# A change to a kernel

A Trainium2 kernel in Tile. Each change is traced through the code before it is run; then its result is given, and at the end why.

## The inputs

From the reference program:

~~~python
kernel_name = 'mk_conv_seq_d2_conv_nchw512_f4ee38'
~~~

The reference program's inputs, by name, type and shape:

~~~text
x: float32 [8, 512, 32, 32]
L0_conv_gn_weight: float32 [512]
L0_conv_gn_bias: float32 [512]
L0_conv_w_qkv: float32 [1536, 512]
L0_conv_b_qkv: float32 [1536]
L0_conv_w_proj: float32 [512, 512]
L0_conv_b_proj: float32 [512]
L1_conv_gamma: float32 [512]
L1_conv_beta: float32 [512]
L1_conv_q_w: float32 [512, 512]
L1_conv_q_b: float32 [512]
L1_conv_k_w: float32 [512, 512]
L1_conv_k_b: float32 [512]
L1_conv_v_w: float32 [512, 512]
L1_conv_v_b: float32 [512]
L1_conv_p_w: float32 [512, 512]
L1_conv_p_b: float32 [512]
~~~

## The kernel

This version passes the check below. Parts that the changes do not touch are left out, as marked.

~~~python
from contextlib import ExitStack
import concourse.bass as bass
import concourse.tile as tile
from concourse import mybir
from concourse.bass import ds, ts
from concourse.masks import make_identity
from concourse._compat import with_exitstack
F32 = mybir.dt.float32
I32 = mybir.dt.int32
AF = mybir.ActivationFunctionType
ALU = mybir.AluOpType
AX = mybir.AxisListType
P = 128
EPS = 1e-5
ORDER = (1, 5, 2, 6, 7, 3, 4)
NBIG = 32
RECIPROCALS_MIN, RECIPROCALS_MAX = 1e-20, 1e20
PARAMS = ["gn_w0", "gn_b0", "bq0", "bk0", "bv0", "bp0", "gn_w1", "gn_b1", "bq1", "bk1", "bv1", "bp1"]
@with_exitstack
def two_attention_blocks_kernel(
    ctx: ExitStack,
    tc: tile.TileContext,
# ... lines 23 to 27 left out
):
    nc = tc.nc
    B, C, T = x.shape
    KC = C // P
    HT = T // 2
    NS = T // P
    const = ctx.enter_context(tc.tile_pool(name="const", bufs=1))
    small = ctx.enter_context(tc.tile_pool(name="small", bufs=3))
    par = const.tile([P, 4 * len(PARAMS)], F32, name="par")
    nc.scalar.dma_start(par, params)
    gm = const.tile([P, 2, P], F32, name="gm")
    nc.scalar.dma_start(gm, gmat.rearrange("l p m -> p l m"))
    ident = const.tile([P, P], F32, name="ident")
    make_identity(nc, ident)
    ones = const.tile([P, P], F32, name="ones")
    nc.vector.memset(ones, 1.0)
    mhalf = const.tile([P, KC], F32, name="mhalf")
    nc.vector.memset(mhalf, -0.5)
    low_recs = const.tile([P, 2, P], F32, name="low_recs")
    nc.vector.memset(low_recs, 1.0)
    all_recs = const.tile([P, 2, P], F32, name="all_recs")
    nc.gpsimd.memset(all_recs, 0.0)
    def matmul(*args, **kw):
        tc.keep_in_program_order(nc.tensor.matmul(*args, **kw))
    def transpose(*args):
        tc.keep_in_program_order(nc.tensor.transpose(*args))
    def pcols(name):
        i = 4 * PARAMS.index(name)
        return par[:, i : i + 4]
    def pcol(name, c):
        return pcols(name)[:, c : c + 1]
    ubias = const.tile([P, KC], F32, name="ubias")
    obias = [const.tile([P, KC], F32, name=f"obias{i}") for i in range(2)]
    dram = ctx.enter_context(tc.tile_pool(name="dram", bufs=1, space=bass.MemoryType.DRAM))
    products = {n: dram.tile([C, C], F32, name=f"product_{n}") for n in "mz"}
    weights = {"q": w[0], "k": w[1], "v": w[2], "p": w[3], **products}
    class GroupNorm:
        def __init__(self, layer, uid, pinned=False):
            self.layer, self.uid, self.pinned = layer, uid, pinned
            self.mv = small.tile([P, KC, 2], F32, tag="mv", name=f"mv_{uid}")
            self.st = [None] * KC
        def half_stats(self, c, half, xh):
            if self.st[c] is None:
                self.st[c] = small.tile([P, 2, 6], F32, tag="bnst", bufs=8, name=f"bnst_{self.uid}_{c}")
            stats = nc.vector.bn_stats(self.st[c][:, half, :], xh)
            if self.pinned:
                tc.keep_in_program_order(stats)
        def end_stats(self, c):
            nc.vector.bn_aggr(self.mv[:, c, :], self.st[c])
        def stats(self, c, xt):
            for i in range(2):
                self.half_stats(c, i, xt[:, ts(i, HT)])
            self.end_stats(c)
        def group_mean(self, ps):
            mean, var = self.mv[:, :, 0], self.mv[:, :, 1]
            matmul(ps, gm[:, self.layer, :], mean, start=True, stop=True)
            self.gmean = small.tile([P, KC], F32, tag="gmean", name=f"gmean_{self.uid}")
            nc.vector.tensor_copy(self.gmean, ps)
            d = small.tile([P, KC], F32, tag="d", name=f"d_{self.uid}")
            nc.vector.tensor_sub(d, mean, self.gmean)
            d2 = small.tile([P, KC], F32, tag="d2", name=f"d2_{self.uid}")
            nc.vector.tensor_mul(d2, d, d)
            self.dv = small.tile([P, KC], F32, tag="dv", name=f"dv_{self.uid}")
            nc.vector.tensor_add(self.dv, d2, var)
        def affine(self, ps):
            matmul(ps, gm[:, self.layer, :], self.dv, start=True, stop=True)
            ve = small.tile([P, KC], F32, tag="ve", name=f"ve_{self.uid}")
            nc.vector.tensor_scalar(ve, ps, EPS, None, ALU.add)
            rstd = small.tile([P, KC], F32, tag="rstd", name=f"rstd_{self.uid}")
            nc.gpsimd.tensor_tensor(rstd, ve, mhalf, ALU.pow)
            self.s = small.tile([P, KC], F32, tag="s", bufs=4, name=f"s_{self.uid}")
            nc.gpsimd.tensor_tensor(self.s, rstd, pcols(f"gn_w{self.layer}"), ALU.mult)
            ms = small.tile([P, KC], F32, tag="ms", name=f"ms_{self.uid}")
            nc.gpsimd.tensor_tensor(ms, self.gmean, self.s, ALU.mult)
            self.b = small.tile([P, KC], F32, tag="b", bufs=4, name=f"b_{self.uid}")
            nc.gpsimd.tensor_tensor(self.b, pcols(f"gn_b{self.layer}"), ms, ALU.subtract)
        def apply(self, engine, dst, src, c):
            s, b = self.s[:, c : c + 1], self.b[:, c : c + 1]
            if engine is nc.scalar:
                tc.keep_in_program_order(nc.scalar.activation(dst, src, AF.Identity, bias=b, scale=s))
            else:
                engine.tensor_scalar(dst, src, s, b, ALU.mult, ALU.add)
    def left_sums(lo, hi, s124, add, sub):
        n = len(lo)
        s1, s2, s4 = ([f(j) for j in range(n)] for f in s124)
        a11, a21, a12, a22 = [l[0] for l in lo], [l[1] for l in lo], [h[0] for h in hi], [h[1] for h in hi]
        steps = [lambda j=j: add(s1[j], a21[j], a22[j]) for j in range(n)]
        steps += [lambda j=j: sub(s2[j], s1[j], a11[j]) for j in range(n)]
        steps += [lambda j=j: sub(a21[j], a11[j], a21[j]) for j in range(n)]
        steps += [lambda j=j: sub(s4[j], a12[j], s2[j]) for j in range(n)]
        return {1: a11, 2: a12, 3: s4, 4: a22, 5: s1, 6: s2, 7: a21}, steps
    def right_sums(lo, hi, t124, sub):
        n = len(lo)
        t1, t2, t4 = ([f(j) for j in range(n)] for f in t124)
        b11, b12, b21, b22 = [l[0] for l in lo], [l[1] for l in lo], [h[0] for h in hi], [h[1] for h in hi]
        steps = [lambda j=j: sub(t1[j], b12[j], b11[j]) for j in range(n)]
        steps += [lambda j=j: sub(t2[j], b22[j], t1[j]) for j in range(n)]
        steps += [lambda j=j: sub(b12[j], b22[j], b12[j]) for j in range(n)]
        steps += [lambda j=j: sub(t4[j], b21[j], t2[j]) for j in range(n)]
        return {1: b11, 2: b21, 3: b22, 4: t4, 5: t1, 6: t2, 7: b12}, steps
    def main_path(ctx):
        big = ctx.enter_context(tc.tile_pool(name="big", bufs=NBIG))
        wpool = ctx.enter_context(tc.tile_pool(name="wpool", bufs=3))
        upool = ctx.enter_context(tc.tile_pool(name="upool", bufs=1))
        rpool = ctx.enter_context(tc.tile_pool(name="rpool", bufs=2))
        rowpool = ctx.enter_context(tc.tile_pool(name="rows", bufs=3, space=bass.MemoryType.DRAM))
        spool = ctx.enter_context(tc.tile_pool(name="spill", bufs=2, space=bass.MemoryType.DRAM))
        ps_acc = ctx.enter_context(tc.tile_pool(name="ps_acc", bufs=2, space=bass.MemoryType.PSUM))
        def big_tile(name, shape=(P, T)):
            return big.tile(list(shape), F32, tag="big", name=name)
        def pair_tile(name):
            return big_tile(name, (P, 2, HT))
        def acc_tile(name):
            return ps_acc.tile([P, HT], F32, tag="acc", name=name)
        ps_pools = []
        ps_stack = ctx.enter_context(ExitStack())
        def psum_pools(stage, bufs):
            finish()
            ps_stack.close()
            ps_pools[:] = [
                ps_stack.enter_context(
                    tc.tile_pool(name=f"ps_{stage}_{n}", bufs=bufs, space=bass.MemoryType.PSUM)
                ) for n in "abc"
            ]
        def load_x(b, c, what):
            t = big_tile(f"{what}_{b}_{c}")
            nc.sync.dma_start(t, x[b, c * P : (c + 1) * P, :])
            return t
        background = []
        def run_background(n):
            for _ in range(min(n, len(background))):
                background.pop(0)()
        tail = []
        def finish():
            while tail:
                tail.pop(0)()
        def wino(uid, mm, done, middle=(6, 2, 5, 7), hooks=(), after=(), back=2):
# ... lines 165 to 167 left out
            def u_tile(what, i):
                return upool.tile([P, HT], F32, tag=f"{what}{i}", bufs=2 if what == "t" else 1, name=f"{what}{i}_{uid}")
            def upper(t, i, what):
                t[i] = u_tile(what, i)
                nc.vector.tensor_add(t[i], ps["b", i], t1[i])
            def step(p):
                n = bank[p]
                for i in range(2):
                    start = (n, i) not in ps
                    if start:
                        ps[n, i] = ps_pools["abc".index(n)].tile([P, HT], F32, tag="ps", name=f"ps{n}{i}_{uid}")
# ... lines 179 to 198 left out
            for p in middle:
                step(p)
            tail.extend([lambda: step(4), lambda: step(3), *after])
        wdram = {n: dram.tile([P, 7, 2, C // 2], F32, name=f"sums_{n}") for n in weights}
        def weight_factors(t):
            return {p: t[:, ORDER.index(p), :, :] for p in range(1, 8)}
        def prepare(n):
            t = wpool.tile([P, 7, 2, C // 2], F32, tag="w", name=f"prepare_{n}")
            half = lambda kh, mh: weights[n][ts(kh, C // 2), ts(mh, C // 2)].rearrange("(k p) m -> p k m", p=P)
            f = weight_factors(t)
            for p, kh, mh in ((1, 0, 0), (7, 0, 1), (4, 1, 1), (2, 1, 0)):
                nc.sync.dma_start(f[p], half(kh, mh))
            _, steps = left_sums(
                [(f[1], f[7])], [(f[2], f[4])], (lambda j: f[5], lambda j: f[6], lambda j: f[3]),
                lambda *a: tc.keep_in_program_order(nc.vector.tensor_add(*a)),
                lambda *a: tc.keep_in_program_order(nc.vector.tensor_sub(*a)),
            )
            return t, steps
        def keep(n, t):
            nc.sync.dma_start(wdram[n], t)
        wdram2 = {n: dram.tile([P, 7, 7, P], F32, name=f"sums2_{n}") for n in "qkm"}
        def keep2(n, t):
            u = wpool.tile([P, 4, 7, P], F32, tag="w", name=f"prepare2_{n}")
            quarter = lambda k, i: t[:, :, k, ts(i, P)]
            a11, a21, a12, a22 = quarter(0, 0), quarter(0, 1), quarter(1, 0), quarter(1, 1)
            s1, s2, s3, s4 = (u[:, i, :, :] for i in range(4))
            for dst, x, y, op in (
                (s1, a21, a22, ALU.add), (s2, s1, a11, ALU.subtract), (s3, a11, a21, ALU.subtract),
                (s4, a12, s2, ALU.subtract),
            ):
                tc.keep_in_program_order(nc.gpsimd.tensor_tensor(dst, x, y, op))
            for j, f in enumerate((a11, a12, s4, a22, s1, s2, s3)):
                nc.sync.dma_start(wdram2[n][:, :, j, :], f)
# ... lines 232 to 237 left out
        def load_weight():
            if uses:
                n = uses.pop(0)
                t = wpool.tile([P, 7 * C], F32, tag="w", name=f"w_{n[0]}_{len(uses)}")
                if isinstance(n, tuple):
                    t = t.rearrange("p (i j m) -> p i j m", i=4, j=7)
                    i = n[1]
                    t = t[:, : 4 - i]
                    nc.sync.dma_start(t, wdram2[n[0]][:, 4 * i : 4 + 3 * i])
                else:
                    t = t.rearrange("p (i k m) -> p i k m", i=7, k=2)
                    nc.sync.dma_start(t, wdram[n])
                loaded.append((n, t))
        def weight_part(n):
            name, t = loaded.pop(0)
            assert name == n
            return t
        def weight(n):
            return weight_factors(weight_part(n))
        def image_factors(h, uid, sub=nc.vector.tensor_sub):
            tiles = [pair_tile(f"t{i}_{uid}") for i in (1, 2, 4)]
            halves = lambda t: (t[:, :HT], t[:, HT:])
            return right_sums(
                [halves(t) for t in h[:2]], [halves(t) for t in h[2:]],
                [lambda j, t=t: t[:, j, :] for t in tiles], sub,
            )
        def by_channel(wf, hf, uid, done, **kw):
            def mm(p, i, ps, start):
                for k in range(2):
                    matmul(ps, wf[p][:, k, ts(i, P)], hf[p][k], start=start and k == 0, stop=k == 1, skip_group_check=True)
            wino(uid, mm, done, **kw)
        def by_token(wf, hf, name, **kw):
            out = [big_tile(f"{name}_{j}", (P, 2, C)) for j in range(NS // 2)]
            def mm(p, i, ps, start):
                for jj in range(2):
                    for k in range(2):
                        matmul(
                            ps[:, ts(jj, C // 2)], hf[p][k][:, ts(2 * i + jj, P)], wf[p][:, k, :],
                            start=start and (jj, k) == (0, 0), stop=(jj, k) == (1, 1), skip_group_check=True,
                        )
            def done(i, r, c, ps, u):
                dst = out[2 * c + i][:, :, ts(r, C // 2)]
                src = ps.rearrange("p (a b) -> p a b", a=2)
                if u is None:
                    nc.scalar.copy(dst, src)
                else:
                    nc.vector.tensor_add(dst, src, u.rearrange("p (a b) -> p a b", a=2))
            wino(name, mm, done, **kw)
            return out
        def biased(out, bias):
            def done(i, r, c, ps, u):
                oc = 2 * r + i
                dst = out[oc][:, ts(c, HT)]
                if u is None:
                    nc.scalar.activation(dst, ps, AF.Identity, bias=bias[:, oc : oc + 1])
                else:
                    nc.vector.scalar_tensor_tensor(dst, ps, bias[:, oc : oc + 1], u, ALU.add, ALU.add)
            return done
        def channel_tiles(name):
            return [big_tile(f"{name}_{c}") for c in range(KC)]
        def conv(wf, hf, bias, name, **kw):
            out = channel_tiles(name)
            by_channel(wf, hf, name, biased(out, bias), **kw)
            return out
        def inner_factors(hf, uid, pin=lambda ins: ins):
            f, steps = {}, []
            for p in ORDER:
                t = big_tile(f"inner{p}_{uid}", (P, 4, 2 * P))
                t1, t2, t3, t4 = (t[:, i, :] for i in range(4))
                b11, b12, b21, b22 = (hf[p][k][:, ts(i, 2 * P)] for k in range(2) for i in range(2))
                f[p] = {1: b11, 2: b21, 3: b22, 4: t4, 5: t1, 6: t2, 7: t3}
                def make(ops=((t1, b12, b11), (t2, b22, t1), (t3, b22, b12), (t4, b21, t2))):
                    for dst, x, y in ops:
                        pin(nc.gpsimd.tensor_tensor(dst, x, y, ALU.subtract))
                steps.append(make)
            return f, steps
        def conv2(n, f, bias, name, hooks=(), after=(), late=None):
            out = channel_tiles(name)
            hooks = list(hooks)
            def blocks(places, r, cc):
                if len(places) == 2 and places[0][0] == places[1][0] and places[0][1] < places[1][1]:
                    t = out[2 * places[0][0] + r].rearrange("p (c q n) -> p c q n", c=2, q=2)
                    return [t[:, :, cc, :]]
                return [
                    out[2 * i + r].rearrange("p (c q n) -> p c q n", c=2, q=2)[:, c : c + 1, cc, :] for i, c in places
                ]
            def add(dst, ps, x):
                n = max(len(dst), len(x))
                for i in range(n):
                    d = dst[i] if len(dst) == n else dst[0][:, i : i + 1, :]
                    nc.vector.tensor_add(d, ps[:, i : i + 1, :] if n > 1 else ps, x[i] if len(x) == n else x[0][:, i : i + 1, :])
            def more(dst, x, y, r, cc):
                (d,), (x,), (y,) = (blocks([at], r, cc) for at in (dst, x, y))
                nc.gpsimd.tensor_tensor(d, x, y, ALU.add)
            def biased_half(i, c):
                if bias is not None:
                    for r in range(2):
                        oc = 2 * i + r
                        t = out[oc][:, ts(c, HT)]
                        tc.keep_in_program_order(nc.scalar.activation(t, t, AF.Identity, bias=bias[:, oc : oc + 1]))
            def pair(s, products, y, x, final):
# ... lines 339 to 341 left out
                def bank(n):
                    ps[n] = ps_pools["abc".index(n)].tile([P, 2, 2 * P], F32, tag="ps", name=f"ps{n}_{name}_{s}")[:, :k, :]
                def keep_tmp(what, tag):
                    tmp[what] = upool.tile([P, 2, 2 * P], F32, tag=f"{tag}{s % 2}", name=f"{what}_{name}_{s}")[:, :k, :]
                    return tmp[what]
                def mm(n, j, start):
                    for i, p in enumerate(products):
                        matmul(
                            ps[n][:, i, :], w[:, i, j - 1, :], f[p][j], start=start and i == 0, stop=True, skip_group_check=True
                        )
                def step(j):
                    if j == 1:
                        bank("a")
                        mm("a", 1, True)
                        bank("b")
                        nc.scalar.copy(ps["b"], ps["a"])
                    elif j == 6:
# ... lines 359 to 361 left out
                        else:
                            add([keep_tmp("u2", "u")], ps["b"], blocks(x, 0, 1))
                            extra(0, 1, True, False)
                    elif j == 2:
                        mm("a", 2, False)
# ... lines 367 to 369 left out
                        else:
                            add(blocks(y, 0, 0), ps["a"], blocks(x, 0, 0))
                            extra(0, 0, True, True)
                    elif j == 5:
                        bank("c")
                        mm("c", 5, True)
                        if x is None:
                            nc.scalar.copy(keep_tmp("c5", "w"), ps["c"])
                        else:
                            add([keep_tmp("c5", "w")], ps["c"], blocks(x, 1, 1))
                            extra(1, 1, True, False)
                    elif j == 7:
                        mm("b", 7, False)
                        add(blocks(y, 1, 1), ps["b"], [tmp["c5"]])
                        extra(1, 1, False, True)
                    elif j == 3:
                        mm("c", 3, False)
                        add(blocks(y, 0, 1), ps["c"], [tmp["u2"]])
                        extra(0, 1, False, True)
                    elif j == 4:
                        mm("b", 4, False)
# ... lines 391 to 393 left out
                        else:
                            add(blocks(y, 1, 0), ps["b"], blocks(x, 1, 0))
                            extra(1, 0, True, True)
                    run_background(1)
                def extra(r, cc, read, written):
                    if products == (7,):
                        if read:
                            more((0, 1), (0, 1), (1, 1), r, cc)
                        if written:
                            more((1, 1), (1, 0), (1, 1), r, cc)
# ... lines 404 to 407 left out
                for g in hooks.pop(0) if hooks else ():
                    g()
                tail.extend([lambda: step(3), lambda: step(4)])
                tail.extend(final)
            weights2 = [weight_part((n, 0))]
            pair(0, (1, 5), [(1, 0), (1, 1)], None, [])
            pair(1, (2, 6), [(0, 0), (0, 1)], [(1, 0), (1, 0)], [load_weight, lambda: biased_half(0, 0)])
            weights2.append(weight_part((n, 1)))
            pair(2, (7,), [(1, 0)], [(0, 1)], [lambda: biased_half(1, 1)])
            last = [lambda: biased_half(1, 0), lambda: biased_half(0, 1)]
            if late is not None:
                late += last
                last = []
            pair(3, (3, 4), [(0, 1), (1, 0)], [(0, 1), (1, 0)], [load_weight, *last, *after])
            return out
        def reciprocals(total, uid, across, queue=nc.sync):
            sums = acc_tile(f"sums_{uid}")[:, : 2 * P].rearrange("p (a b) -> p a b", a=2)
            for i in range(4):
                matmul(sums[ts(i, 32), :, :], ones[:, :32], total[:, :, ts(i, P)], start=True, stop=True)
            rc = rpool.tile([P, 2, P], F32, tag="rc", name=f"rc_{uid}")
            nc.vector.reciprocal(rc, sums)
            nc.vector.tensor_tensor(low_recs, low_recs, rc, ALU.min)
            nc.gpsimd.tensor_tensor(all_recs, all_recs, rc, ALU.add)
            rows = rowpool.tile([2, 4, P], F32, tag="rows", name=f"rows_{uid}")
# ... lines 432 to 437 left out
            else:
                r = rpool.tile([P, HT], F32, tag="r", name=f"r_{uid}")
# ... lines 440 to 443 left out
        def attention0(b, q, k, v, a, extra):
            n = 0
            for hp in range(KC):
                for tb in (0, 1) if hp < KC - 1 else (1, 0):
# ... lines 448 to 450 left out
                    for s in range(NS):
                        sc = ps_pools[n % 3].tile([P, 2, HT], F32, tag="sc", name=f"sc_{uid}_{s}")
                        n += 1
                        for j in range(2):
                            matmul(
                                sc[:, j, :], k[hp][ts(j, 64), ts(s, P)], q[hp][ts(j, 64), ts(tb, HT)],
                                start=True, stop=True,
                            )
                        e = pair_tile(f"e_{uid}_{s}")
# ... lines 460 to 462 left out
                        elif s > 1:
                            nc.vector.tensor_add(total, total, e)
                        es.append(e)
                    for f in extra.pop(0) if extra else ():
                        f()
# ... lines 468 to 486 left out
        def scores1(b, gf, hf, uid, hooks):
# ... lines 488 to 493 left out
            def part(j):
                def mm(p, i, ps, start):
                    for k in range(2):
                        matmul(
                            ps, hf[p][k][:, ts(2 * j + i, P)], gf[p][k], start=start and k == 0, stop=k == 1, skip_group_check=True
                        )
                def done(i, r, c, ps, u):
# ... lines 501 to 507 left out
                    if (r, c) == (1, 0):
                        if s == 0:
                            background.append(lambda: nc.gpsimd.tensor_copy(flat, e[0]))
                        else:
                            background.append(lambda: nc.vector.tensor_add(flat, flat, e[s]))
                    elif (r, c) == (0, 1):
                        background.append(lambda: nc.vector.tensor_add(flat, flat, e[s]))
                        if i == 1:
                            t = [pair_tile(f"t{n}_{uid}_{j}") for n in (1, 2, 4)]
                            fs, steps = right_sums(
                                [halves(e[2 * j + n]) for n in range(2)], [halves(e[4 + 2 * j + n]) for n in range(2)],
                                [lambda n, t=t: t[:, n, :] for t in t], nc.vector.tensor_sub,
                            )
                            for p in fs:
                                ef[p] += fs[p]
                            background.extend(steps)
                wino(f"sc_{uid}_{j}", mm, done, middle=(6, 2, 5, 7) if j else (2, 5, 6, 7), hooks=hooks[j])
            for j in range(2):
                part(j)
            return e, total, ef
        def values1(b, zf, ef, r, xt, uid, hooks):
            def mm(p, i, ps, start):
                for k in range(4):
                    matmul(
                        ps, zf[p][k // 2][:, k % 2, ts(i, P)], ef[p][k], start=start and k == 0, stop=k == 3, skip_group_check=True
                    )
            def done(i, row, c, ps, u):
                oc = 2 * row + i
                o = upool.tile([P, HT], F32, tag="o", bufs=2, name=f"o_{uid}_{oc}_{c}")
                if u is None:
                    nc.vector.tensor_mul(o, ps, r[:, c, :])
                else:
                    nc.vector.tensor_add(o, ps, u)
                    nc.vector.tensor_mul(o, o, r[:, c, :])
                xh = xt[oc][:, ts(c, HT)]
                nc.vector.scalar_tensor_tensor(xh, o, obias[1][:, oc : oc + 1], xh, ALU.add, ALU.add)
                nc.sync.dma_start(out[b, oc * P : (oc + 1) * P, ts(c, HT)], xh)
            wino(f"av_{uid}", mm, done, middle=(2, 5, 6, 7), hooks=hooks, back=4)
        def raw(n, i):
            ts_ = [pair_tile(f"raw{n}_{h}") for h in range(2)]
            for kc in range(KC):
                nc.sync.dma_start(ts_[kc // 2][:, kc % 2, :], w[i, ts(kc, P), :])
            return [ts_[kc // 2][:, kc % 2, :] for kc in range(KC)]
        def ps_tile(n, name):
            return acc_tile(name) if n == "acc" else ps_pools["abc".index(n)].tile([P, HT], F32, tag="ps", name=name)
        def spread(f, n):
            for i in range(n):
                f(i, nc.scalar.copy if i % 2 else nc.vector.tensor_copy)
        def natural(wt, nm, banks):
            ts_ = [pair_tile(f"nat{nm}_{h}") for h in range(2)]
            t = [ts_[o // 2][:, o % 2, :] for o in range(KC)]
            pt = [ps_tile(banks[o // 2], f"tr_w{nm}_{o}") for o in range(KC)]
            for kc in range(KC):
                for o in range(KC):
                    transpose(pt[o][:, ts(kc, P)], wt[kc][:, ts(o, P)], ident)
            spread(lambda o, copy: tc.keep_in_program_order(copy(t[o], pt[o])), KC)
            return t
        def product(lhs, rhs, nm, hooks=()):
            hooks = dict(hooks)
            ts_ = [pair_tile(f"prod{nm}_{h}") for h in range(2)]
            for ic in range(KC):
                ps = ps_tile("a", f"ps_w{nm}_{ic}")
                for kc in range(KC):
                    matmul(ps, lhs[kc][:, ts(ic, P)], rhs[kc], start=(kc == 0), stop=(kc == KC - 1))
                    if ic * KC + kc in hooks:
                        hooks[ic * KC + kc]()
                nc.scalar.copy(ts_[ic // 2][:, ic % 2, :], ps)
                if ic % 2:
                    nc.sync.dma_start(
                        products[nm][ts(ic // 2, C // 2), :].rearrange("(kc p) o -> p kc o", p=P), ts_[ic // 2]
                    )
        def bias_products(lhs):
            n = len(lhs)
            ps = acc_tile("ps_bias")
            for kc in range(KC):
                for i, (m, vec) in enumerate(lhs):
                    matmul(ps[32 * i : 32 * i + 1, :], pcol(vec, kc), m[kc], start=(kc == 0), stop=(kc == KC - 1))
            row = big_tile("bias_rows")
            rows = dram.tile([n, C], F32, name="bias_rows_dram")
            for i in range(n):
                nc.vector.tensor_copy(row[32 * i : 32 * i + 1, :C], ps[32 * i : 32 * i + 1, :])
            nc.sync.dma_start(rows, row[0 : 32 * n : 32, :C])
            cols = const.tile([P, n, KC], F32, name="bias_cols")
            for i in range(n):
                nc.sync.dma_start(cols[:, i, :], rows[i].rearrange("(c p) -> p c", p=P))
            return [cols[:, i, :] for i in range(n)]
        def prologue():
            raw_k = raw("k", 5)
            raw_q = raw("q", 4)
            h0 = [load_x(0, c, "h0") for c in range(KC)]
            first = {n: prepare(n) for n in "vqk"}
            wk = natural(raw_k, "k", ("a", "b"))
            wq = natural(raw_q, "q", ("c", "acc"))
            norm = GroupNorm(0, "0_0", pinned=True)
            for c in range(KC):
                norm.stats(c, h0[c])
            hf, steps = image_factors(h0, "h0_0")
            def normed():
                norm.affine(acc_tile("gvar_0_0")[:, :KC])
                for c in range(KC):
                    norm.apply(nc.scalar if c % 2 else nc.gpsimd, h0[c], h0[c], c)
            product(
                wq, wk, "m", {6: lambda: norm.group_mean(acc_tile("gmean_0_0")[:, :KC]), 9: normed},
            )
            raw_v = raw("v", 6)
            raw_p = raw("p", 7)
            for f in first["v"][1]:
                f()
            background.extend(steps)
            for n in "qk":
                background.extend(first[n][1])
            v = by_token(weight_factors(first["v"][0]), hf, "v0_0", middle=(2, 5, 6, 7), back=4)
            finish()
            run_background(len(background))
            keep("v", first["v"][0])
            x1 = [load_x(1, c, "x1") for c in range(KC)] if B > 1 else []
            norm1 = GroupNorm(0, "0_1")
            background.extend(lambda c=c: norm1.stats(c, x1[c]) for c in range(len(x1)))
            q = conv(weight_factors(first["q"][0]), hf, pcols("bq0"), "q0_0")
            keep2("q", first["q"][0])
            k = conv(weight_factors(first["k"][0]), hf, pcols("bk0"), "k0_0")
            finish()
            keep2("k", first["k"][0])
            norm1.group_mean(acc_tile("gmean_0_1")[:, :KC])
            raw_p0 = raw("p0", 3)
            wv = natural(raw_v, "v", "bc")
            product(wv, raw_p, "z")
            norm1.affine(acc_tile("gvar_0_1")[:, :KC])
            bias = bias_products([(wk, "bq1"), (raw_p, "bv1"), (raw_p0, "bv0")])
            later = []
            for n in "pzm":
                t, steps = prepare(n)
                later.append(steps)
                later.append([lambda n=n, t=t: keep(n, t)])
            later[1].append(load_weight)
            later.append([
                lambda: tc.keep_in_program_order(nc.vector.tensor_copy(ubias, bias[0])),
                lambda: tc.keep_in_program_order(nc.vector.tensor_add(obias[1], bias[1], pcols("bp1"))),
                lambda: tc.keep_in_program_order(nc.vector.tensor_add(obias[0], bias[2], pcols("bp0"))),
            ])
            return v, q, k, norm1, later, lambda: (keep2("m", t), load_weight())
        psum_pools("first", 2)
        v, q, k, norm0, later, more_later = prologue()
        spills = {}
        def load_again(b, c, what):
            t = big_tile(f"{what}_{b}_{c}")
            nc.sync.dma_start(t, spills[b][c])
            return t
        def all_background():
            run_background(len(background))
        def begun(load, norm, b, what):
            t = [None] * KC
            def start(c):
                t[c] = load(b, c, what)
            return (
                t, [lambda c=c: start(c) for c in range(KC)],
                [lambda c=c: norm.apply(nc.scalar, t[c], t[c], c) for c in range(KC)],
            )
        def projection(b, af, xt, hooks=()):
            norm = GroupNorm(1, f"1_{b}", pinned=True)
            stats, rest = [], []
            def residual(i, r, c, ps, u):
                oc = 2 * r + i
                xh = xt[oc][:, ts(c, HT)]
                tc.keep_in_program_order(
                    nc.vector.scalar_tensor_tensor(xh, ps, obias[0][:, oc : oc + 1], xh, ALU.add, ALU.add)
                )
                if (r, c) == (1, 1):
                    rest.append(lambda: tc.keep_in_program_order(nc.vector.tensor_add(xh, xh, u)))
                elif u is not None:
                    nc.vector.tensor_add(xh, xh, u)
                stats.append(lambda: norm.half_stats(oc, c, xh))
                if c == 1 - r:
                    stats.append(lambda: norm.end_stats(oc))
            def add_rest():
                for f in rest:
                    f()
            def store():
                spills[b] = spool.tile([KC, P, T], F32, tag="spill", name=f"spill_{b}")
                for c in range(KC):
                    nc.sync.dma_start(spills[b][c], xt[c])
            by_channel(
                weight("p"), af, f"p_{b}", residual, middle=(5, 6, 7, 2), hooks=[[], [], hooks, [], [add_rest]],
                after=[load_weight, store],
            )
            return norm, stats
        def norm_hooks(norm, uid):
            return [
                [], [all_background], [lambda: norm.group_mean(acc_tile(f"gmean_{uid}")[:, :KC])],
                [lambda: norm.affine(acc_tile(f"gvar_{uid}")[:, :KC])],
            ]
        def values(b, hf, hooks=()):
            inner, steps = inner_factors(hf, f"h0_{b}")
            background.extend(steps)
            norm = None
            if b + 1 < B:
                norm = GroupNorm(0, f"0_{b + 1}")
                for c in range(KC):
                    background.append(lambda c=c: norm.stats(c, load_x(b + 1, c, "ahead")))
            v = by_token(weight("v"), hf, f"v0_{b}", middle=(2, 5, 6, 7), hooks=hooks, back=4, after=[load_weight])
            return v, inner, norm
        def keys_and_queries(b, f, norm, hooks):
            k = conv2("k", f, None, f"k0_{b}", hooks)
            hooks = [[all_background], [], []]
            if norm:
                hooks[1].append(lambda: norm.group_mean(acc_tile(f"gmean_0_{b + 1}")[:, :KC]))
                hooks[2].append(lambda: norm.affine(acc_tile(f"gvar_0_{b + 1}")[:, :KC]))
            late = []
            q = conv2("q", f, pcols("bq0"), f"q0_{b}", hooks, late=late)
            return q, k, late
        def layer1_scores(b, hf, inner):
            after = [lambda: background.extend(gsteps)]
            if inner:
                g = conv2("m", inner, ubias, f"g1_{b}", after=after)
            else:
                g = conv(weight("m"), hf, ubias, f"g1_{b}", middle=(2, 5, 6, 7), back=4, after=[load_weight, *after])
            stiles = [pair_tile(f"sg{i}_{b}") for i in (1, 2, 4)]
            halves = lambda t: (t[:, :HT], t[:, HT:])
            gf, gsteps = left_sums(
                [halves(t) for t in g[:2]], [halves(t) for t in g[2:]],
                [lambda j, t=t: t[:, j, :] for t in stiles], nc.vector.tensor_add, nc.vector.tensor_sub,
            )
            return gf
        def layer1_rest(b, hf, gf, hooks, ahead):
            finish()
            e, total, ef = scores1(b, gf, hf, f"1_{b}", hooks)
            state = {}
            def sums():
                state["r"] = reciprocals(total, f"1_{b}", True)
            z = by_token(
                weight("z"), hf, f"z1_{b}", hooks=[[], [], [], [], [sums]], back=3,
                after=[load_weight, lambda: background.extend(zsteps)],
            )
            all_background()
            xt = [load_again(b, c, "x") for c in range(KC)]
            stiles = [big_tile(f"sz{i}_{b}", (P, 2, 2, C // 2)) for i in (1, 2, 4)]
            halves = lambda t: (t[:, :, : C // 2], t[:, :, C // 2 :])
            zf, zsteps = left_sums(
                [halves(t) for t in z[:2]], [halves(t) for t in z[2:]],
                [lambda j, t=t: t[:, j, :, :] for t in stiles], nc.vector.tensor_add, nc.vector.tensor_sub,
            )
            values1(b, zf, ef, state["r"], xt, f"1_{b}", ahead)
        for b in range(B):
            extra = [[] for _ in range(2 * 2 * KC)]
            for i, fs in enumerate(later):
                extra[i] += fs
            later = []
            h, loads, applies = [], [], []
            if b > 0:
                h, loads, applies = begun(load_again, norm1, b - 1, "h1")
            elif B > 1:
                h, loads, applies = begun(load_x, norm0, 1, "h0")
            for f in loads:
                f()
            for i, f in enumerate(applies):
                extra[2 * i + 1].append(f)
            a = channel_tiles(f"a0_{b}")
            af, steps = image_factors(a, f"a_{b}", lambda *t: tc.keep_in_program_order(nc.vector.tensor_sub(*t)))
            if b > 0:
                hf, t = image_factors(h, f"h1_{b - 1}")
                extra[0] += late
                for i, fs in enumerate((t[:1], t[1:2], (t[2], t[4]), (t[6], t[3]), (t[5], t[7]), steps[:2], steps[2:4])):
                    extra[2 * i + 3] += fs
            elif B > 1:
                hf, t = image_factors(h, "h0_1")
                for i, fs in enumerate((t[:2], (t[2], t[4]), (t[6], t[3]), (t[5], t[7]))):
                    extra[2 * i + 7] += fs
            psum_pools(f"attention_{b}", 1)
            scaled = attention0(b, q, k, v, a, extra)
            if b > 0:
                for f in steps[4:7]:
                    f()
            psum_pools(f"products_{b}", 2)
            xt = [load_x(b, c, "x") for c in range(KC)]
            if b > 0:
                inner, sums2 = inner_factors(hf, f"h1_{b - 1}", tc.keep_in_program_order)
                for f in sums2:
                    f()
                norm1, stats = projection(b, af, xt, [scaled, steps[7]])
                gf = layer1_scores(b - 1, hf, inner)
                if b + 1 < B:
                    h, loads, applies = begun(load_x, norm0, b + 1, "h0")
                else:
                    h, loads, applies = begun(load_again, norm1, b, "h1")
                ahead = [loads, *([f] for f in applies)]
                hooks = [[], [], [lambda: background.extend(stats)]], norm_hooks(norm1, f"1_{b}")
                layer1_rest(b - 1, hf, gf, hooks, ahead)
                if b + 1 < B:
                    hf, steps = image_factors(h, f"h0_{b + 1}")
                    background.extend(steps)
                    v, f, norm0 = values(b + 1, hf)
                    q, k, late = keys_and_queries(b + 1, f, norm0, ())
            elif B > 1:
                more_later()
                v, f, norm0 = values(1, hf, [[], steps[:4], steps[4:7], [scaled, steps[7]]])
                norm1, stats = projection(0, af, xt)
                load_weight()
                hooks = norm_hooks(norm1, "1_0")
                hooks[0].append(lambda: background.extend(stats))
                q, k, late = keys_and_queries(1, f, norm0, hooks)
            else:
                for f in (*steps[:7], scaled, steps[7]):
                    f()
                all_background()
                norm1, stats = projection(0, af, xt)
                finish()
                background.extend(stats)
                for f in sum(norm_hooks(norm1, "1_0"), []):
                    f()
                h, loads, applies = begun(load_again, norm1, 0, "h1")
                for f in loads + applies:
                    f()
        hf, steps = image_factors(h, f"h1_{B - 1}")
        background.extend(steps)
        gf = layer1_scores(B - 1, hf, None)
        layer1_rest(B - 1, hf, gf, ((), ()), ())
        finish()
        good = small.tile([P, 2], F32, tag="good", name="good")
        for i, (t, op, limit, within) in enumerate(
            ((low_recs, ALU.min, RECIPROCALS_MIN, ALU.is_ge), (all_recs, ALU.add, RECIPROCALS_MAX, ALU.is_le))
        ):
            extreme = small.tile([P, 1], F32, tag="extreme", name=f"extreme{i}")
            nc.vector.tensor_reduce(extreme, t, AX.XY, op)
            nc.vector.tensor_scalar(good[:, i : i + 1], extreme, limit, None, within)
        both = small.tile([P, 1], F32, tag="both", name="both")
        nc.vector.tensor_mul(both, good[:, 0:1], good[:, 1:2])
        ps = acc_tile("ps_good")
        matmul(ps[0:1, 0:1], both, ones[:, 0:1], start=True, stop=True)
        nc.vector.tensor_scalar(flag, ps[0:1, 0:1], -1.0, float(P), ALU.mult, ALU.add)
    def general_path(b, ctx):
        imgs = ctx.enter_context(tc.tile_pool(name="gimg", bufs=1))
        qkpool = ctx.enter_context(tc.tile_pool(name="gqka", bufs=1))
        work = ctx.enter_context(tc.tile_pool(name="gwork", bufs=2))
        ps_sc = ctx.enter_context(tc.tile_pool(name="gps_sc", bufs=2, space=bass.MemoryType.PSUM))
        ps_acc = ctx.enter_context(tc.tile_pool(name="gps_acc", bufs=2, space=bass.MemoryType.PSUM))
        wpool = ctx.enter_context(tc.tile_pool(name="gw", bufs=2))
        def weight(n):
            t = wpool.tile([P, KC, C], F32, tag="w", name=f"g_w_{n}")
            nc.sync.dma_start(t, weights[n].rearrange("(kc p) o -> p kc o", p=P))
            return t
        def acc_tile(name):
            return ps_acc.tile([P, HT], F32, tag="acc", name=name)
        def normed(layer, xt):
            norm = GroupNorm(layer, f"general_{layer}")
            for c in range(KC):
                norm.stats(c, xt[c])
            norm.group_mean(acc_tile(f"g_gmean_{layer}")[:, :KC])
            norm.affine(acc_tile(f"g_gvar_{layer}")[:, :KC])
            h = [imgs.tile([P, T], F32, tag=f"h{c}", name=f"g_h{layer}_{c}") for c in range(KC)]
            for c in range(KC):
                norm.apply(nc.vector, h[c], xt[c], c)
            return h
        def by_channel(wt, h, biases, name):
            t = [qkpool.tile([P, T], F32, tag=f"{name}{oc}", name=f"g_{name}_{oc}") for oc in range(KC)]
            for oc in range(KC):
                for th in range(2):
                    ps = acc_tile(f"g_ps_{name}_{oc}_{th}")
                    for kc in range(KC):
                        nc.tensor.matmul(
                            ps, wt[:, kc, ts(oc, P)], h[kc][:, ts(th, HT)], start=(kc == 0), stop=(kc == KC - 1)
                        )
                    nc.vector.tensor_scalar(t[oc][:, ts(th, HT)], ps, biases[:, oc : oc + 1], None, ALU.add)
            return t
        def by_token(wt, h, name):
            t = qkpool.tile([P, NS, C], F32, tag="v", name=f"g_{name}")
            for s in range(NS):
                ps = acc_tile(f"g_ps_{name}_{s}")
                for kc in range(KC):
                    nc.tensor.matmul(ps, h[kc][:, ts(s, P)], wt[:, kc, :], start=(kc == 0), stop=(kc == KC - 1))
                nc.vector.tensor_copy(t[:, s, :], ps)
            return t
        def softmax_transposed(score, scale, uid):
            sc = ps_sc.tile([P, T], F32, tag="sc", name=f"g_sc_{uid}")
            for sh in range(2):
                score(sc[:, ts(sh, HT)], sh)
            top = work.tile([P, 1], F32, tag="top", name=f"g_top_{uid}")
            nc.vector.tensor_reduce(top, sc, AX.X, ALU.max)
            ntop = work.tile([P, 1], F32, tag="ntop", name=f"g_ntop_{uid}")
            nc.vector.tensor_scalar(ntop, top, -scale, None, ALU.mult)
            e = work.tile([P, T], F32, tag="e", name=f"g_e_{uid}")
            rsum = work.tile([P, 1], F32, tag="rsum", name=f"g_rsum_{uid}")
            nc.scalar.activation(e, sc, AF.Exp, bias=ntop, scale=scale, accum_out=rsum)
            rinv = work.tile([P, 1], F32, tag="rinv", name=f"g_rinv_{uid}")
            nc.vector.reciprocal(rinv, rsum)
            nc.vector.tensor_scalar(e, e, rinv, None, ALU.mult)
            eT = work.tile([P, NS, P], F32, tag="eT", name=f"g_eT_{uid}")
            for g in range(NS // 4):
                pt = acc_tile(f"g_tr_{uid}_{g}")
                for j in range(4):
                    nc.tensor.transpose(pt[:, ts(j, P)], e[:, ts(4 * g + j, P)], ident)
                nc.vector.tensor_copy(eT[:, ts(g, 4), :], pt.rearrange("p (a b) -> p a b", a=4))
            return eT
        xt = [imgs.tile([P, T], F32, tag=f"x{c}", name=f"g_x_{c}") for c in range(KC)]
        for c in range(KC):
            nc.sync.dma_start(xt[c], x[ds(b, 1), c * P : (c + 1) * P, :].rearrange("b p t -> (b p) t"))
        h = normed(0, xt)
        q = by_channel(weight("q"), h, pcols("bq0"), "q")
        k = by_channel(weight("k"), h, pcols("bk0"), "k")
        v = by_token(weight("v"), h, "v0")
        a = [qkpool.tile([P, T], F32, tag=f"a{c}", name=f"g_a_{c}") for c in range(KC)]
        for hp in range(KC):
            for t in range(NS):
                ps = acc_tile(f"g_av0_{hp}_{t}")
                for j in range(2):
                    rows = slice(j * 64, (j + 1) * 64)
                    def score(dst, sh, rows=rows):
                        nc.tensor.matmul(dst, q[hp][rows, ts(t, P)], k[hp][rows, ts(sh, HT)], start=True, stop=True)
                    eT = softmax_transposed(score, (C // 8) ** -0.5, f"0_{hp}_{t}_{j}")
                    for s in range(NS):
# ... lines 917 to 935 left out
            def score(dst, sh):
                for kc in range(KC):
                    nc.tensor.matmul(
                        dst, g[kc][:, ts(t, P)], h[kc][:, ts(sh, HT)], start=(kc == 0), stop=(kc == KC - 1)
                    )
# ... lines 941 to 951 left out
    flag = const.tile([1, 1], I32, name="flag")
# ... lines 953 to 958 left out
def kernel(**inputs):
# ... lines 960 to 963 left out
    B, C, H, W = x.shape
    NH, KC = 8, C // P
# ... lines 966 to 986 left out
    args = [nc.dram_tensor(n, a.shape, mybir.dt.from_np(a.dtype), kind="ExternalInput").ap() for n, a in arrays.items()]
    args.append(nc.dram_tensor("out", (B, C, H * W), F32, kind="ExternalOutput").ap())
# ... lines 989 to 993 left out
~~~

## The check

Each version is built for the chip and then run in the instruction-level simulator with its race detector on. The run must end, and the outputs must be finite and agree with the reference within bounds. A version can fail by a data race, a semaphore race, a deadlock, NaN or inf, wrong values, a read of memory that it has not written, or a refusal by the build. The simulator fills memory that was never written with NaN and refuses most reads of bytes that still belong to an earlier tile. Tile gives a tile its slot at its first write; tiles of one tag take their slots in the order in which the code first writes them, while other ready work may be reordered; a deadlock over slots is found when the kernel is built.

## Change 1, to the kernel above

~~~diff
--- before.py
+++ after.py
@@ -625,9 +625,12 @@
             background.extend(lambda c=c: norm1.stats(c, x1[c]) for c in range(len(x1)))
             q = conv(weight_factors(first["q"][0]), hf, pcols("bq0"), "q0_0")
             keep2("q", first["q"][0])
-            k = conv(weight_factors(first["k"][0]), hf, pcols("bk0"), "k0_0")
+            t, steps = prepare("m")
+            k = conv(weight_factors(first["k"][0]), hf, pcols("bk0"), "k0_0", hooks=[[], [], [], [], steps])
             finish()
             keep2("k", first["k"][0])
+            keep("m", t)
+            keep2("m", t)
             norm1.group_mean(acc_tile("gmean_0_1")[:, :KC])
             raw_p0 = raw("p0", 3)
             wv = natural(raw_v, "v", "bc")
@@ -635,19 +638,19 @@
             norm1.affine(acc_tile("gvar_0_1")[:, :KC])
             bias = bias_products([(wk, "bq1"), (raw_p, "bv1"), (raw_p0, "bv0")])
             later = []
-            for n in "pzm":
+            for n in "pz":
                 t, steps = prepare(n)
                 later.append(steps)
-                later.append([lambda n=n, t=t: keep(n, t)])
-            later[1].append(load_weight)
+                later.append([lambda n=n, t=t: keep(n, t), load_weight])
             later.append([
                 lambda: tc.keep_in_program_order(nc.vector.tensor_copy(ubias, bias[0])),
                 lambda: tc.keep_in_program_order(nc.vector.tensor_add(obias[1], bias[1], pcols("bp1"))),
                 lambda: tc.keep_in_program_order(nc.vector.tensor_add(obias[0], bias[2], pcols("bp0"))),
+                load_weight,
             ])
-            return v, q, k, norm1, later, lambda: (keep2("m", t), load_weight())
+            return v, q, k, norm1, later
         psum_pools("first", 2)
-        v, q, k, norm0, later, more_later = prologue()
+        v, q, k, norm0, later = prologue()
         spills = {}
         def load_again(b, c, what):
             t = big_tile(f"{what}_{b}_{c}")
@@ -664,7 +667,7 @@
                 [lambda c=c: norm.apply(nc.scalar, t[c], t[c], c) for c in range(KC)],
             )
         def projection(b, af, xt, hooks=()):
-            norm = GroupNorm(1, f"1_{b}", pinned=True)
+            norm = GroupNorm(1, f"1_{b}", pinned=b > 0)
             stats, rest = [], []
             def residual(i, r, c, ps, u):
                 oc = 2 * r + i
@@ -790,7 +793,7 @@
                 else:
                     h, loads, applies = begun(load_again, norm1, b, "h1")
                 ahead = [loads, *([f] for f in applies)]
-                hooks = [[], [], [lambda: background.extend(stats)]], norm_hooks(norm1, f"1_{b}")
+                hooks = [[], [], [lambda: background.extend(stats)]], [[], *norm_hooks(norm1, f"1_{b}")]
                 layer1_rest(b - 1, hf, gf, hooks, ahead)
                 if b + 1 < B:
                     hf, steps = image_factors(h, f"h0_{b + 1}")
@@ -798,10 +801,8 @@
                     v, f, norm0 = values(b + 1, hf)
                     q, k, late = keys_and_queries(b + 1, f, norm0, ())
             elif B > 1:
-                more_later()
                 v, f, norm0 = values(1, hf, [[], steps[:4], steps[4:7], [scaled, steps[7]]])
                 norm1, stats = projection(0, af, xt)
-                load_weight()
                 hooks = norm_hooks(norm1, "1_0")
                 hooks[0].append(lambda: background.extend(stats))
                 q, k, late = keys_and_queries(1, f, norm0, hooks)
~~~

### Trace

1. The hunks in order.
 - Prologue, key conv: `prepare("m")` moves in front of the key conv (tag "w", 3 slots). Its four vector steps become hook 4 of that conv, and `keep("m", t)` and `keep2("m", t)` follow it.
 - Prologue, `later`: five entries, not seven, with a `load_weight` in entries 1, 3 and 4. The returned lambda goes.
 - Call: unpacks five values.
 - `projection`: `pinned=b > 0`, for the bn_stats on VectorE.
 - Main loop, b > 0: `[[], *norm_hooks(...)]` shifts the norm hooks one place later in the second score part.
 - Main loop, b = 0: `more_later()` and one `load_weight()` go.

2. Names and closures. `return v, q, k, norm1, later` meets `v, q, k, norm0, later = prologue()`: five against five. `keep("m", t)` and `keep2("m", t)` run before `for n in "pz"` rebinds `t`, so they take the m tile. The new `steps` overwrites a list already consumed by `background.extend(steps)`. The remaining lambda binds `n=n, t=t`. `wdram` covers all `weights`, m included, and `wdram2` has "qkm".

3. Source bytes of the m tile. `prepare("m")` reads `weights["m"]`, the DRAM tile `products["m"]`. Its writer is `product(wq, wk, "m", ...)`, which sends two halves at ic = 1 and ic = 3, so 256 rows each and all 512. That call precedes in program order, and Tile tracks the read after write on the tile. The four loads fill f[1], f[7], f[4], f[2]; the steps write f[5], f[6], f[7] in place and f[3]. All seven planes are written before `keep("m", t)`, provided hook 4 runs.

4. Does hook 4 of a wino run? The lines of `wino` that pop hooks are left out. Printed callers rely on the same index: `hooks=[[], [], hooks, [], [add_rest]]` in projection and `hooks=[[], [], [], [], [sums]]` for z. The first would leave its residual unfinished, and the second would leave `state["r"]` unset, if index 4 were skipped. `conv` forwards `**kw` through `by_channel` to `wino`. The hook therefore runs inside the key conv, ahead of `finish()` and the keeps.

5. Slots of tag "w" in the prologue, first writes in order: v, q, k (3 slots full), u_q, t_m, u_k, u_m, t_p, t_z.
 - u_q needs v's slot. The v product ended at `finish()` and `keep("v", ...)` reads it; it frees.
 - t_m needs either u_q's or q's slot. The suspicion: q's steps 4 and 3 sit in `tail` and are issued inside the key conv, after `prepare("m")` in the text. Can t_m wait for them in a circle? If it takes u_q's slot, it waits for the stores of `keep2("q")`, which wait on GpSimd subtractions that read the finished q tile. If it takes q's slot, it waits for PE steps of the q tail. Those read q weights and `hf` and need nothing from t_m.
 - The users of t_m are vector steps at hook 4 and then both keeps, textually behind the q tail. Pinned vector work ahead of them (stats of h0, first sums) waits on none of them. No cycle in either case.

6. The rest of the slots.
 - u_k takes whichever of q and u_q is left; both are released without t_m.
 - u_m needs k's or u_k's slot. k frees after the key conv's `finish()` and the direct stores of `keep2("k")`; u_k after its stores. Neither needs u_m.
 - The GpSimd pins put keep2 q, k, m in that order, the same as the allocation order.
 - t_p and t_z follow into slots freed by u_k, k, t_m or u_m; t_m frees after its seven-plane store and the keep2 reads.
 The space of the pool does not grow: the u tile has shape [P, 4, 7, P], which is 3584 floats, equal to 7·2·256.

7. Operands of the moved code. `keep2` uses `nc.gpsimd.tensor_tensor` on SBUF tiles only, and the Trainium skill's ban on GpSimd in PSUM is not touched. The steps are VectorE adds and subtractions with both inputs at partition 0, so the quadrant mismatch hazard does not arise. The stores are plain DMAs with dim 0 as partition.

8. `load_weight` counts, B > 1. Before: one at `later[1]`, one in `more_later`, one after `projection`: three, plus values' `after` and projection's `after`. Now: three inside attention, plus the same two. The list `uses` is left out, but printed calls demand v, p, ("k",0), ("k",1), ("q",0) in that order through `assert name == n`.
 Before: v and p ahead of values; ("k",0) by values' tail; ("k",1) by the direct call; ("q",0) by projection's tail. Now: v, p, ("k",0) in attention; ("k",1) by values' tail; ("q",0) by projection's tail. Both lists hand out by FIFO, so each assert meets the same name.

9. Are the bytes there? v: `keep("v")` in the prologue. p: loaded at `later[3]`, stored by `keep("p")` at `later[1]`, whose sums are `later[0]`. ("k",0): `wdram2["k"]`, stored by `keep2("k")` in the prologue. All writers precede in program order. For B = 1 the printed consumers are p, m, z; m is kept in the prologue and z is stored at `later[3]` ahead of the third load, so an early load has its writer too.

10. Slots in attention: t_p and t_z hold two, w_v takes the third. At `later[3]` w_p takes t_p's slot, free after `keep("p")`. At `later[4]` w_k0 takes t_z's slot, free after `keep("z")` of `later[3]`. Three slots are now full with v, p, k0. Does anything need a fourth before v is done? The removed `keep2("m")` was the one that would have; it now ran in the prologue. The next request is ("k",1), in the tail behind values' steps 4 and 3: v is fully used, its slot frees. ("q",0) comes behind projection's steps 4 and 3: p frees. Then pair 1's final `load_weight` comes after both pairs on ("k",0). Each request has an older tile whose last reader already precedes it.

11. `later` in `extra`: five entries go into 16 places, each still ahead of its user. `obias[0]` is read by projection after attention, and `ubias` by `layer1_scores`. `extra[4]` runs after `extra[2]` and `extra[3]`, so the pins keep one direction.

12. Unpinned stats of layer 1 at b = 0. Does the pin carry correctness? `half_stats` reads `xh` and writes `st[c][:, half, :]`; `bn_aggr` reads `st`; `matmul(ps, gm..., mean)` reads `mv`. All are tile accesses that Tile orders. Tag "bnst" has 8 slots with four tiles per norm, and each tile frees at its own aggregate, so an older norm cannot be held by a newer one. Dropping the pin removes an edge and no data order.

13. Shifted norm hooks. Part 1 now runs: index 2 `all_background`, index 3 `group_mean`, index 4 `affine`. `stats` enters `background` at index 2 of part 0 and is drained by index 2 of part 1, ahead of `group_mean`. `norm.s` and `norm.b` are made at index 4, before z and before the applies in `values1`'s hooks. Could `total` be incomplete at z's `sums`? Draining one hook later removes from the FIFO everything the earlier drain did and whatever was queued since, so no more items remain for z than before. The two norm `acc` tiles free after `gmean`'s copy and the `EPS` add, ahead of `sums`.

14. Weighing. The riskiest new access is the load of t_m into a "w" slot while the q conv's tail is unissued; `tail` is run by the key conv and reads nothing of t_m, and Tile's release waits for all readers, so it is neither a race nor a cycle. The load of ("k",0) fills the third slot and is closed by `keep("z")` ahead of it. What remains open is the unseen hook popping in `wino` and the unseen `uses`, both supported by printed callers. The forecast is that the version passes.

Verdict before the run: it passes the check (chance of passing: 87 in 100).

### Result

The version passed the check. It also gave the right result on a Trainium2 chip.

## Why change 1 passed

A near version produced NaN or inf:

~~~text
NonfiniteError: sums_m_109 has 458752 nan elements, 100%
~~~

From that version to this one:

~~~diff
--- before.py
+++ after.py
@@ -630,4 +630,5 @@
             finish()
             keep2("k", first["k"][0])
+            keep("m", t)
             keep2("m", t)
             norm1.group_mean(acc_tile("gmean_0_1")[:, :KC])
~~~

The easiest place to break is the plain sums of "m". Before, the `"pzm"` loop stored them through `keep(n, t)`. The loop is now `"pz"`, so the only store left into `wdram["m"]` is the new `keep("m", t)` beside `keep2("m", t)`.

`keep2` does not replace it: it fills `wdram2["m"]`, which only tuple entries such as ("m", 0) load. After the loop over images, `layer1_scores(B - 1, hf, None)` takes `weight("m")`, and `load_weight` fetches a plain name with `nc.sync.dma_start(t, wdram[n])`. That load needs all seven planes.

They exist: `prepare("m")` loads four, its four steps, placed in hook 4 of the key conv, form the rest (one in place), and both keeps follow `finish()`, before the loop rebinds `t`.

The near version lacks only `keep("m", t)`. Its message, `sums_m_109 has 458752 nan elements, 100%`, matches the tile named `sums_m`: 128 · 7 · 2 · 256 = 458752, the whole tile, so nothing had written it. The rule comes from the check's text: never-written memory holds NaN. The message names the tile but not the reading instruction; likely it is that last load.

The trace in hindsight. The forecast was right. Steps 2 and 3 decide it: `keep("m", t)` binds the m tile, and all seven planes are written before it. The gap is that step 9 names the stored m only for B = 1 ("m is kept in the prologue"); the last `weight("m")`, which runs for B > 1 too, is not followed, and step 14 ranks a slot above it.

Step 4 (hooks), step 5 (when the q tail is issued), step 8 (`uses`) and step 13 (background order) rested on left-out lines. The pass settles them for the tested shape: the asserts held, no slot cycle arose and the values agreed. The chip run gave the right result too. Other batch sizes: not run.

To carry over. When a name is taken out of a loop that prepares and stores several weights, list each DRAM form of that weight (`wdram` and `wdram2` here) with its later readers, and check that each form still has a writer before the first read.
